# Reshaping the TensorE filler work between the first expert's slot picks and the second pair's placement

A Trainium2 kernel in raw Bass, reviewed for correctness before it was run.

## The reference

~~~python
import numpy as np
import jax
import jax.numpy as jnp
def _softmax(x, axis=-1):
    return jax.nn.softmax(x, axis=axis)
def _gelu(x):
    return jax.nn.gelu(x, approximate=True)
def _silu(x):
    return jax.nn.silu(x)
def _sigmoid(x):
    return jax.nn.sigmoid(x)
def _layernorm(x, axis=-1, eps=1e-05):
    m = jnp.mean(x, axis=axis, keepdims=True)
    v = jnp.var(x, axis=axis, keepdims=True)
    return (x - m) / jnp.sqrt(v + eps)
def _scatter_add(tgt, idx, src, axis=0):
    return tgt.at[idx].add(src)
def _segment_sum(src, seg, n):
    return jax.ops.segment_sum(src, seg, n)
kernel_name = 'mk_flamingo_gated_d1_seqx_r4_6940cc'
def setup_inputs(seed: int=0):
    np.random.seed(seed)
    _w = jnp.asarray
    def _rec_inputs():
        import jax
        import jax.numpy as jnp
        _rk = jax.random.key(seed)
        x = -0.0002928 + 1 * jax.random.normal(jax.random.fold_in(_rk, 1), (64, 128, 256), jnp.float32)
        _lenS = 128 - jax.random.randint(jax.random.fold_in(_rk, 7), (64,), 0, max(1, 128 // 4) + 1, jnp.int32)
        _lenS2 = 128 - jax.random.randint(jax.random.fold_in(_rk, 8), (64,), 0, max(1, 128 // 4) + 1, jnp.int32)
        _ctx_1024P = jax.random.normal(jax.random.fold_in(_rk, 11), (64, 16, 256), jnp.float32)
        _ctx_1024c = jax.random.dirichlet(jax.random.fold_in(_rk, 511), 0.3 * jnp.ones((16,), jnp.float32), (64, 128))
        _ctx_1024t = jnp.einsum('bsk,bkd->bsd', _ctx_1024c, _ctx_1024P)
        _ctx_1024t = _ctx_1024t * jax.lax.rsqrt(jnp.mean(jnp.square(_ctx_1024t)) + 1e-12) * 0.953939
        ctx_1024 = -1.39393e-06 + 0.999914 * (_ctx_1024t + 0.3 * jax.random.normal(jax.random.fold_in(_rk, 611), (64, 128, 256), jnp.float32))
        _validS = jnp.arange(128)[None, :] < _lenS[:, None]
        _validS2 = jnp.arange(128)[None, :] < _lenS2[:, None]
        _causal = jnp.tril(jnp.ones((128, 128), dtype=bool))
        mask_BxS2_ik0 = jnp.where(jnp.broadcast_to(_validS2[:, :], (64, 128)), 0, 1).astype(jnp.int32)
        _g = jax.random.normal(jax.random.fold_in(_rk, 9001), (2, 1), jnp.float32)
        _g = jnp.sign(_g) * jnp.maximum(jnp.abs(_g), 1.0) + (_g == 0) * 1.0
        g_xattn = _g[0]
        g_ffn = _g[1]
        return (x, ctx_1024, mask_BxS2_ik0, g_xattn, g_ffn)
    x, ctx_1024, mask_BxS2_ik0, g_xattn, g_ffn = _rec_inputs()
    def _L0_xattn_setup():
        import jax, jax.numpy as jnp
        import numpy as np
        NUM_HEADS = 16
        key = jax.random.key(seed)
        ks = jax.random.split(key, 10)
        B, S, D = (2, 512, 256)
        q = jax.random.normal(ks[0], (B, S, D), dtype=jnp.float32)
        k = jax.random.normal(ks[1], (B, S, D), dtype=jnp.float32)
        v = jax.random.normal(ks[2], (B, S, D), dtype=jnp.float32)
        mask = jax.random.randint(ks[3], (B, S), 0, 2, dtype=jnp.int32)
        scale = 0.02
        Wq = jax.random.normal(ks[4], (D, D), dtype=jnp.float32) * scale
        bq = jax.random.normal(ks[5], (D,), dtype=jnp.float32) * scale
        Wk = jax.random.normal(ks[6], (D, D), dtype=jnp.float32) * scale
        bk = jax.random.normal(ks[7], (D,), dtype=jnp.float32) * scale
        Wv = jax.random.normal(ks[8], (D, D), dtype=jnp.float32) * scale
        bv = jax.random.normal(ks[9], (D,), dtype=jnp.float32) * scale
        return {'q': q, 'k': k, 'v': v, 'mask': mask, 'Wq': Wq, 'bq': bq, 'Wk': Wk, 'bk': bk, 'Wv': Wv, 'bv': bv}
    _L0_xattn_all = _L0_xattn_setup()
    _L0_xattn_in = {k: v for k, v in _L0_xattn_all.items() if k in ('Wq', 'bq', 'Wk', 'bk', 'Wv', 'bv')}
    del _L0_xattn_all
    def _L0_ffn_setup():
        import jax, jax.numpy as jnp
        import numpy as np
        B, T, C, H, E = (4, 512, 256, 512, 8)
        CAPACITY_FACTOR = 1.0
        key = jax.random.key(seed)
        ks = jax.random.split(key, 5)
        scale = 0.02
        return {'x': jax.random.normal(ks[0], (B, T, C), dtype=jnp.float32), 'Wg': jax.random.normal(ks[1], (E, C), dtype=jnp.float32) * scale, 'W1': jax.random.normal(ks[2], (E, H, C), dtype=jnp.float32) * scale, 'W2': jax.random.normal(ks[3], (E, C, H), dtype=jnp.float32) * scale, 'W3': jax.random.normal(ks[4], (E, H, C), dtype=jnp.float32) * scale}
    _L0_ffn_all = _L0_ffn_setup()
    _L0_ffn_in = {k: v for k, v in _L0_ffn_all.items() if k in ('Wg', 'W1', 'W2', 'W3')}
    del _L0_ffn_all
    return {'x': x, 'ctx_1024': ctx_1024, 'mask_BxS2_ik0': mask_BxS2_ik0, 'g_xattn': g_xattn, 'g_ffn': g_ffn, 'L0_xattn_Wq': _L0_xattn_in['Wq'], 'L0_xattn_bq': _L0_xattn_in['bq'], 'L0_xattn_Wk': _L0_xattn_in['Wk'], 'L0_xattn_bk': _L0_xattn_in['bk'], 'L0_xattn_Wv': _L0_xattn_in['Wv'], 'L0_xattn_bv': _L0_xattn_in['bv'], 'L0_ffn_Wg': _L0_ffn_in['Wg'], 'L0_ffn_W1': _L0_ffn_in['W1'], 'L0_ffn_W2': _L0_ffn_in['W2'], 'L0_ffn_W3': _L0_ffn_in['W3']}
def reference(x, ctx_1024, mask_BxS2_ik0, g_xattn, g_ffn, L0_xattn_Wq, L0_xattn_bq, L0_xattn_Wk, L0_xattn_bk, L0_xattn_Wv, L0_xattn_bv, L0_ffn_Wg, L0_ffn_W1, L0_ffn_W2, L0_ffn_W3):
    import jax
    import jax.numpy as jnp
    def _L0_xattn_ref(q, k, v, mask, Wq, bq, Wk, bk, Wv, bv):
        import jax, jax.numpy as jnp
        import numpy as np
        NUM_HEADS = 16
        B, S, D = q.shape
        H = NUM_HEADS
        dh = D // H
        Qh = (q @ Wq + bq).reshape(B, S, H, dh)
        Kh = (k @ Wk + bk).reshape(B, S, H, dh)
        Vh = (v @ Wv + bv).reshape(B, S, H, dh)
        scores = jnp.einsum('bqhd,bkhd->bhqk', Qh, Kh) / jnp.sqrt(jnp.float32(10.0))
        scores = jnp.where(mask[:, None, None, :] == 0, jnp.float32(-1000000000.0), scores)
        probs = jax.nn.softmax(scores, axis=-1)
        out = jnp.einsum('bhqk,bkhd->bqhd', probs, Vh).reshape(B, S, D)
        return out
    def _L0_ffn_ref(x, Wg, W1, W2, W3):
        import jax, jax.numpy as jnp
        import numpy as np
        B, T, C, H, E = (4, 512, 256, 512, 8)
        CAPACITY_FACTOR = 1.0
        b, t, c = x.shape
        e = Wg.shape[0]
        n = b * t
        capacity = max(1, int(CAPACITY_FACTOR * n / e))
        x_flat = x.reshape(n, c)
        scores = (x_flat @ Wg.T).T
        top_vals, token_idx = jax.lax.top_k(scores, capacity)
        token_w = jax.nn.softmax(top_vals, axis=-1)
        xg = x_flat[token_idx]
        h = jax.nn.silu(jnp.einsum('eic,ehc->eih', xg, W1)) * jnp.einsum('eic,ehc->eih', xg, W3)
        y = jnp.einsum('eih,ech->eic', h, W2) * token_w[..., None]
        out = jnp.zeros_like(x_flat).at[token_idx.reshape(-1)].add(y.reshape(-1, c))
        return out.reshape(b, t, c)
    x = x + jnp.tanh(g_xattn[0]) * _L0_xattn_ref(_layernorm(x, axis=-1), ctx_1024, ctx_1024, mask_BxS2_ik0, L0_xattn_Wq, L0_xattn_bq, L0_xattn_Wk, L0_xattn_bk, L0_xattn_Wv, L0_xattn_bv)
    x = x + jnp.tanh(g_ffn[0]) * _L0_ffn_ref(_layernorm(x, axis=-1), L0_ffn_Wg, L0_ffn_W1, L0_ffn_W2, L0_ffn_W3)
    return x
_drawn_inputs = setup_inputs
def setup_inputs(seed=0):
    import zlib
    import numpy as np
    out = dict(_drawn_inputs(seed))
    spreads = {}
    factors = {'L0_xattn_Wq': 6.76,
     'L0_xattn_bq': 8.0,
     'L0_xattn_Wk': 6.787,
     'L0_xattn_bk': 8.0,
     'L0_xattn_bv': 3.638,
     'L0_ffn_Wg': 8.0,
     'L0_ffn_W1': 8.0,
     'L0_ffn_W2': 8.0,
     'L0_ffn_W3': 8.0}
    for name, (base, spread) in spreads.items():
        noise = np.random.default_rng([zlib.crc32(name.encode()), seed]).standard_normal(out[name].shape)
        drawn = base * np.exp(spread * noise) if base else spread * noise
        out[name] = jnp.asarray(drawn.astype(out[name].dtype))
    for name, factor in factors.items():
        out[name] = (out[name] * factor).astype(out[name].dtype)
    return out
~~~

## The kernel before

This version passed the check below.

Parts that the change does not touch are left out, as marked.

~~~python
from contextlib import ExitStack
import numpy as np
import concourse.bass as bass
from concourse import mybir
F32 = mybir.dt.float32
BF16 = mybir.dt.bfloat16
FP16 = mybir.dt.float16
F32R = mybir.dt.float32r
I32 = mybir.dt.int32
U32 = mybir.dt.uint32
ALU = mybir.AluOpType
ACT = mybir.ActivationFunctionType
AX_X = mybir.AxisListType.X
P = 128
D = 256
HEADS = 16
DH = 16
GB = 4
GT = GB * P
KD = D // P
VW = 32
EPS = 1e-5
MASKED = float(2 ** 30)
SCALE = 1.0 / float(np.sqrt(np.float32(10.0)))
E = 8
F = 512
ROW = D + E
HI, MID, LO = range(3)
Q_ROWS = [HI, HI, HI, MID, MID, LO]
K_ROWS = [HI, MID, LO, HI, MID, HI]
SPLIT = len(Q_ROWS) * DH
MASK_ROW, MAX_ROW = SPLIT, SPLIT + 1
A_K, B_K = SPLIT + 1, SPLIT + 3
MAGIC = 1597463007.0
Q_SENT, K_SENT = 16 * 6, 16 * 7
LN_OPS = 16
ROUNDS = 10
DVE_CUTS, ACT_CUTS = 3, 3
CUTS = DVE_CUTS + ACT_CUTS
SLOTS = CUTS * ROUNDS + 1
CHUNKS = P // E
BIG = 1e30
OT_AT = 2
R_AT, ST_AT = P, 2 * P
# ... lines 45 to 95 left out
def attention(nc, ctx, w, x, ctx_t, mask, g_x, wq, bq, wk, bk, wv, bv, wg_t, out, rows, scores_t,
              mask_bias):
    n_tok = x.shape[0]
    NB = n_tok // P
    NG = NB // GB
    def sb(name, shape, dt=F32):
        return ctx.enter_context(nc.sbuf_tensor(name, shape, dt))
    def sem(name):
        return ctx.enter_context(nc.semaphore(name))
    def bank(name, dt=F32):
        return ctx.enter_context(nc.psum_tensor(name, [P, 512], dt))
# ... lines 107 to 197 left out
    VIA_TILE = NG - 5
# ... lines 199 to 204 left out
    with nc.Block() as block:
        @block.sync
        def _(sp):
# ... lines 208 to 230 left out
            def stack_q(g):
# ... lines 232 to 234 left out
                for part, ready in ((HI, q_hi), (MID, q_mid), (LO, q_lo)):
                    sp.wait_ge(ready, g.times(2, 2))
                    for r, have in enumerate(Q_ROWS):
                        if have == part:
                            sp.dma_start(stacked(q_st[g.p], r), flat(q_part, part)).then_inc(s_q[g.p], 16)
            def stack_k(g):
# ... lines 241 to 246 left out
                for part, ready in ((HI, k_hi), (MID, k_mid), (LO, k_lo)):
                    sp.wait_ge(ready, g.times(2, 2))
                    for r, have in enumerate(K_ROWS):
                        if have == part:
                            sp.dma_start(stacked(k_st[g.p], r), flat(k_part, part)).then_inc(s_k[g.p], 16)
# ... lines 252 to 536 left out
        def _(dve):
# ... lines 538 to 584 left out
            def score_ends(g):
                if g.ok:
                    dve.wait_ge(r_out, g.times(1, 1))
                    dve.sem_inc(passed, 1)
                    at = g.times(1)
                    for i, op in enumerate((ALU.max, ALU.min)):
                        col = rm[:, i, at:at + 1] if isinstance(at, int) else rm[:, i, bass.ds(at, 1)]
                        dve.tensor_reduce(col, scores_of(g), AX_X, op, negate=(i == 1)).then_inc(rm_done, 1)
# ... lines 593 to 724 left out
        def _(pe):
            pe.wait_ge(w["s_id"], 2)
            def front(g, u):
                if not g.ok:
                    return
                i = u % 2
                ps = f_bank(g, i)
                if isinstance(g.k, int) and g.k + g.p == 0:
                    wait(pe, f_free[i], u // 2)
# ... lines 734 to 738 left out
                if u < 2:
                    pe.wait_ge(s_xn, g.times(4, 4))
                    for t in range(GB):
                        mm = pe.transpose(ps[:, t * P:(t + 1) * P], xn[:, t, u * P:(u + 1) * P], ident[:])
                elif u < 6:
                    wt, src = (wk_sb, c_t[g.p]) if u < 4 else (wq_sb, xn_t)
# ... lines 745 to 751 left out
                    for k in range(KD):
                        mm = pe.matmul(ps[:], wt[:, k, i * P:(i + 1) * P], src[:, k, :], start=(k == 0), stop=(k == KD - 1))
                else:
                    if isinstance(g.k, int):
                        pe.wait_ge(s_wv, 32)
                    for t in range(2):
                        tok = (2 * (u - 6) + t) * P
                        for k in range(KD):
                            mm = pe.matmul(ps[:, t * D:(t + 1) * D], c_t[g.p][:, k, tok:tok + P], wv_sb[:, k, :],
                                           start=(k == 0), stop=(k == KD - 1))
                mm.then_inc(f_done, 1)
            def scores(b, q):
# ... lines 764 to 770 left out
                for i in range(4):
                    h, tok = 4 * q + i, slice(b.j * P, (b.j + 1) * P)
                    mm = pe.matmul(a_ps[q % 2][:, i * P:(i + 1) * P], q_st[g.p][0:A_K, h, tok], k_st[g.p][0:A_K, h, tok],
                                   start=True, stop=True)
                mm.then_inc(a_done, 1)
            def scores_t_(b, q):
# ... lines 777 to 782 left out
                for i in range(4):
                    h, tok = 4 * q + i, slice(b.j * P, (b.j + 1) * P)
                    mm = pe.matmul(b_ps[q % 2][:, i * P:(i + 1) * P], k_st[g.p][0:B_K, h, tok], q_st[g.p][0:B_K, h, tok],
                                   start=True, stop=True)
                mm.then_inc(b_done, 1)
            def values(b, q, back):
# ... lines 789 to 797 left out
                for i in range(4):
                    h = 4 * q + i
                    mm = pe.matmul(pv_ps[VW * i:VW * (i + 1), q * P:(q + 1) * P], v_aug[b.group.p][:, b.j, h, :],
                                   p_t[b.s % 2][:, h, :], start=True, stop=True)
                if q == 3:
                    mm.then_inc(pv_done, 1)
# ... lines 804 to 823 left out
            def turns():
                pe.wait_ge(max_done, 4 * NB)
                pe.wait_ge(s_turn, 3)
                pe.wait_ge(s_again, 2)
                pe.matmul(a_ps[1][:, 0:P], expert_of[:], expert_of[:], start=True, stop=True)
                pe.matmul(a_ps[1][:, P:P + GB], row_of[:], in_turn[:], start=True, stop=True).then_inc(s_same_ps, 1)
            def spread_ends():
                pe.wait_ge(s_ends, 1)
                for i in range(2):
                    mm = pe.matmul(a_ps[0][:, i * P:(i + 1) * P], ends[:, i:i + 1].to_broadcast([P, P]), ident[:], start=True, stop=True)
                mm.then_inc(s_bcast, 1)
            def max_t(b):
# ... lines 836 to 897 left out
TRANS_AT = {0: 0, 2: 1, 3: 2, 5: 3}
SPLIT_AT = {1: 0, 3: 1, 5: 2}
PICK_RING = 4
FIND_CONSTS = 28
LEFT_AT, START_AT, DIFF_AT, Z_AT = 0, 1, P, 511
PAIR_OF = {1: 2, 3: 3}
def choose_and_run(nc, ctx, w, rows, scores_t, g_f, w1_t, w3_t, w2_t, out):
    n_tok = out.shape[0]
    CAP = n_tok // E
    ST = CAP // P
    T = n_tok // P
    TP = 2 * T
    EP = E // 2
    NG = n_tok // GT
    HT = CAP // 512
    SPAN = CAP // HT
    TT = SPAN // P
    FT = F // P
    TRANS = KD * HT
    HID = HT * FT
    def sb(name, shape, dt=F32):
        return ctx.enter_context(nc.sbuf_tensor(name, shape, dt))
    def sem(name):
        return ctx.enter_context(nc.semaphore(name))
# ... lines 922 to 947 left out
    idx_add = [sb(f"idx_add{p}", [P, ST], U32) for p in range(2)]
    gf_raw, gf, ones = sb("gf_raw", [P, 1]), sb("gf", [P, 1]), sb("ones3", [P, P])
    w1 = [sb(f"w1_{p}", [P, KD, F]) for p in range(2)]
    w3 = [sb(f"w3_{p}", [P, KD, F]) for p in range(2)]
# ... lines 952 to 954 left out
    x_lo = [sb(f"x_lo{p}", [P, KD, CAP], F32R) for p in range(2)]
    w_hi = [[sb(f"w{i}_hi{p}", [P, KD, F], F32R) for i in (1, 3)] + [sb(f"w2_hi{p}", [P, FT, D], F32R)] for p in range(2)]
    w_lo = [[sb(f"w{i}_lo{p}", [P, KD, F], F32R) for i in (1, 3)] + [sb(f"w2_lo{p}", [P, FT, D], F32R)] for p in range(2)]
    raw_s, e_s, sum_s, inv = sb("raw_s", [P, ST]), sb("e_s", [P, ST]), sb("sum_s", [P, 1]), sb("inv", [P, 1])
# ... lines 959 to 963 left out
    banks = [ctx.enter_context(nc.psum_tensor(f"bank{i}", [P, 512], F32)) for i in range(8)]
    tot_ps, bound_ps, th_ps = banks[0], banks[1], banks[2]
    t_ps, h1_ps, y_ps, h3_ps = banks[1:3], banks[3:5], banks[5:7], [banks[7], banks[0]]
    z_ps = y_ps[1][:, Z_AT:Z_AT + 1]
    mat_ps = [banks[7], banks[0], t_ps[1], t_ps[1]]
    later_ps = [h1_ps[0], h1_ps[1], h3_ps[1]]
    def pick_ps(n):
        if n < ST + TT:
            return banks[3 + n % PICK_RING][:, 0:P + 1]
        i = n % ST if n >= 2 * ST else n - ST - TT
        b = later_ps[i // 3] if n >= 2 * ST else y_ps[i // 3]
        return b[:, (i % 3) * (P + 1):(i % 3 + 1) * (P + 1)]
    s_ts = sem("s_ts")
# ... lines 977 to 985 left out
    s_xg = [[sem(f"s_xg{p}_{h}") for h in range(HT)] for p in range(2)]
    w_hi_done, w_lo_done, x_hi_done = sem("w_hi_done"), sem("w_lo_done"), sem("x_hi_done")
    t_done, t_out = sem("t_done"), sem("t_out")
    s_raw, s_es, z_done, s_inv, s_wt = sem("s_raw"), sem("s_es"), sem("z_done"), sem("s_inv"), sem("s_wt")
# ... lines 990 to 1012 left out
    def gpsimd(pool):
# ... lines 1014 to 1040 left out
        c.link(pool.tensor_tensor(tile_diff[:], tile_diff[:], from_last[:], ALU.subtract))
        c.link(pool.iota(slot[:], [[1, CAP]], base=0, channel_multiplier=0, allow_small_or_imprecise_dtypes=True))
        c.link(pool.iota(slot_of[:], [[P, ST]], base=0, channel_multiplier=1, allow_small_or_imprecise_dtypes=True))
        c.link(pool.memset(diff[:, :, P:P + 1], float(P)))
        for b in range(2):
            c.link(pool.affine_select(out=diff[:, :, P:P + 1], in_=diff[:, :, P:P + 1], compare_op=ALU.not_equal, fill=0.0,
                                      base=-T * b, pattern=[[0, EP], [0, 1]], channel_multiplier=1))
        c.link(pool.memset(ones[:], 1.0))
        assert c.n == FIND_CONSTS
        def gather(e, halves):
# ... lines 1051 to 1077 left out
    def scalar(act):
# ... lines 1079 to 1087 left out
        def weights_hi(e, i):
            if e < E:
# ... lines 1090 to 1092 left out
                else:
                    wait(act, y_done, ST * (e - 1))
                act.activation(w_hi[e % 2][i][:], raw_w[e % 2][i][:], ACT.Copy).then_inc(w_hi_done, 1)
        def tokens_hi(e, i):
            if e < E:
                k, h = i % KD, i // KD
                act.wait_ge(t_done, TRANS * e + i + 1)
                wait(act, h3_done, HID * (e - 1))
                act.activation(x_hi[e % 2][:, k, h * SPAN:(h + 1) * SPAN], t_ps[i % 2][:, 0:SPAN], ACT.Copy).then_inc(x_hi_done, 1)
        def weigh(e):
            if e < E:
# ... lines 1104 to 1115 left out
        def y_copy(e, st):
            act.wait_ge(y_done, ST * e + st + 1)
            act.wait_ge(s_wt, e + 1)
            wait(act, s_add[st], 16 * e)
            act.activation(y[st][:], y_ps[st % 2][:, 0:D], ACT.Copy, scale=weight[e % 2][:, st:st + 1]).then_inc(y_out, 1)
        for r in range(ROUNDS):
            count_(r)
# ... lines 1123 to 1147 left out
    def vector(dve):
# ... lines 1149 to 1230 left out
        def list_of(e, h):
            if e < E:
                for i in range(HT):
                    wait(dve, s_xg[e % 2][i], 16 * TT * (e // 2))
                dve.wait_ge(s_pos, ST * e + (h + 1) * TT)
                cols = slice(h * TT, (h + 1) * TT)
                dve.tensor_copy(idx[e % 2][:, cols], pos[:, ST * e + h * TT:ST * e + (h + 1) * TT]).then_inc(s_idx, 1)
        def list_to_add(e):
            for st in range(ST):
                wait(dve, s_add[st], 16 * (e - 1))
            dve.tensor_copy(idx_add[e % 2][:], pos[:, ST * e:ST * (e + 1)]).then_inc(s_idx_add, 1)
        def weights_lo(e, i):
            if e < E:
                dve.wait_ge(w_hi_done, 3 * e + i + 1)
                if i < 2:
                    wait(dve, h3_done, HID * (e - 1))
                else:
                    wait(dve, y_done, ST * (e - 1))
                dve.tensor_tensor(w_lo[e % 2][i][:], raw_w[e % 2][i][:], w_hi[e % 2][i][:].bitcast(F32), ALU.subtract).then_inc(w_lo_done, 1)
        def tokens_lo(e, i):
            if e < E:
                k, h = i % KD, i // KD
                dve.wait_ge(x_hi_done, TRANS * e + i + 1)
                wait(dve, h3_done, HID * (e - 1))
                cols = slice(h * SPAN, (h + 1) * SPAN)
                dve.tensor_tensor(x_lo[e % 2][:, k, cols], t_ps[i % 2][:, 0:SPAN], x_hi[e % 2][:, k, cols].bitcast(F32),
                                  ALU.subtract).then_inc(t_out, 1)
        def raw(e):
            if e < E:
                for h in range(HT):
                    dve.wait_ge(s_xg[e % 2][h], 16 * TT * (e // 2 + 1))
                wait(dve, s_es, e)
                dve.tensor_copy(raw_s[:].unsqueeze(2), xg[e % 2][:, :, D + e:D + e + 1]).then_inc(s_raw, 1)
        def weights(e):
            dve.wait_ge(z_done, e + 1)
            dve.reciprocal(inv[:], z_ps).then_inc(s_inv, 1)
            dve.wait_ge(s_inv, e + 1)
            dve.wait_ge(s_gf, 1)
            wait(dve, y_out, ST * (e - 1))
            dve.tensor_scalar(weight[e % 2][:], e_s[:], inv[:, 0:1], gf[:, 0:1], ALU.mult, ALU.mult).then_inc(s_wt, 1)
        def gate(e, n):
            dve.wait_ge(h3_done, HID * e + n + 1)
            dve.wait_ge(silu_done, HID * e + n + 1)
            dve.tensor_tensor(act_h[n % 4][:], act_h[n % 4][:], h3_ps[n % 2][:, 0:SPAN], ALU.mult).then_inc(gate_done, 1)
        def product_lo(e, n):
            dve.wait_ge(hid_hi_done, HID * e + n + 1)
            if n % FT == 0:
                wait(dve, y_done, ST * (e - 1) + (n // FT + 1) * TT)
            dve.tensor_tensor(hid_lo[n // FT][:, n % FT, :], act_h[n % 4][:], hid_hi[n // FT][:, n % FT, :].bitcast(F32),
                              ALU.subtract).then_inc(hid_lo_done, 1)
        rank_tied(0)
        choose(0)
        place_slots(0)
        for h in range(HT):
            positions(0, range(h * TT, (h + 1) * TT))
            list_of(0, h)
        weights_lo(0, 0)
        weights_lo(0, 1)
        rank_tied(1)
        choose(1)
        place_slots(1)
        positions(1, range(0, TT))
        list_of(1, 0)
        tokens_lo(0, 0)
        tokens_lo(0, 1)
        weights_lo(0, 2)
        for e in range(E):
            lag = 2 if e == 0 else 1
            a = PAIR_OF.get(e)
            for n in range(HID):
                if (e, n) == (0, 2):
                    tokens_lo(0, 2)
                    tokens_lo(0, 3)
                    raw(0)
                gate(e, n)
                if a is not None and n == 5:
                    choose(a)
                if n > 0:
                    product_lo(e, n - 1)
                if e == 0 and n == 1:
                    positions(1, range(TT, TT + 3))
                if e == 0 and n == 2:
                    positions(1, range(TT + 3, ST))
                    list_of(1, 1)
                if n == (3 if e == 0 else 1):
                    weights(e)
                if n == 3:
                    list_to_add(e)
                if a is not None and n == 1:
                    rank_tied(a)
                if n - lag in SPLIT_AT:
                    weights_lo(e + 1, SPLIT_AT[n - lag])
            product_lo(e, HID - 1)
            raw(e + 1)
            if a is not None:
                place_slots(a)
            positions(e + 2, range(0, 3))
            tokens_lo(e + 1, 0)
            positions(e + 2, range(3, 6))
            tokens_lo(e + 1, 1)
            positions(e + 2, range(6, ST))
            for h in range(HT):
                list_of(e + 2, h)
            tokens_lo(e + 1, 2)
            tokens_lo(e + 1, 3)
    def tensor(pe):
        pe.wait_ge(w["s_ends"], 1)
        pe.matmul(bound_ps[:, 0:P], ends[:, 0:1].to_broadcast([P, P]), ident[:], start=True, stop=True).then_inc(s_bcast, 1)
        for r in range(ROUNDS):
            pe.wait_ge(s_cnt_d, DVE_CUTS * (r + 1))
            pe.matmul(tot_ps[:, 0:DVE_CUTS], same[:], cnt_d[:], start=True, stop=True)
            pe.wait_ge(s_cnt_a, ACT_CUTS * (r + 1))
            pe.matmul(tot_ps[:, DVE_CUTS:CUTS], same_act[:], cnt_a[:], start=True, stop=True).then_inc(s_tot, 1)
        pe.wait_ge(s_find, FIND_CONSTS)
        pe.wait_ge(s_pair, 1)
        pe.matmul(th_ps[0:TP, 0:2 * EP], parity[:].rearrange("p b t -> p (b t)"), by_pair[:].rearrange("p a i -> p (a i)"),
                  start=True, stop=True).then_inc(s_th_ps, 1)
        def left(a):
            pe.wait_ge(s_place, a + 1)
            pe.wait_ge(s_above, a + 1)
            if a > 1:
                pe.wait_ge(t_out, TRANS * (2 * a - 2))
            at = mat_ps[a][0:TP, LEFT_AT:LEFT_AT + 1]
            pe.matmul(at, ones_h[:], eighth[:], start=True, stop=False)
            pe.matmul(at, less_half[:], n_above[:, a:a + 1], start=False, stop=False)
            pe.matmul(at, less_before[:], place[:, a, P - 1:P], start=False, stop=True).then_inc(s_left, 1)
        def starts(a):
            pe.wait_ge(s_count, a + 1)
            pe.matmul(mat_ps[a][0:TP, START_AT:START_AT + 1], before[:], count[:, a, P - 1:P], start=True, stop=True)
            at = mat_ps[a][0:TP, DIFF_AT:DIFF_AT + P]
            pe.matmul(at, tile_diff[:], count[:, a, :], start=True, stop=False)
            pe.matmul(at, from_last[:], count[:, a, P - 1:P].to_broadcast([TP, P]), start=False, stop=True).then_inc(s_start, 1)
        def picks(e, sts):
            if e < E:
                a, rows_ = e // 2, slice((e % 2) * T, (e % 2 + 1) * T)
                for st in sts:
                    n = ST * e + st
                    if st == 0:
                        pe.wait_ge(s_begun, 2 * (a + 1))
                    if n < ST + TT:
                        wait(pe, s_pos, n - (PICK_RING - 1))
                    pe.matmul(pick_ps(n), begun[rows_, a, st * P:(st + 1) * P], diff[rows_, a, :],
                              start=True, stop=True).then_inc(s_pick, 1)
        def transposes(e, i):
            if e < E:
                k, h = i % KD, i // KD
                pe.wait_ge(s_xg[e % 2][h], 16 * TT * (e // 2 + 1))
                wait(pe, t_out, TRANS * e + i - 1)
                if i == 1 and e - 1 in PAIR_OF:
                    pe.wait_ge(s_begun, 2 * (PAIR_OF[e - 1] + 1))
                for t in range(TT):
                    mm = pe.transpose(t_ps[i % 2][:, t * P:(t + 1) * P], xg[e % 2][:, h * TT + t, k * P:(k + 1) * P], ident[:])
                mm.then_inc(t_done, 1)
        def total(e):
            pe.wait_ge(s_es, e + 1)
            wait(pe, y_out, ST * e)
            pe.matmul(z_ps, ones[:], sum_s[:], start=True, stop=True).then_inc(z_done, 1)
        def products(ps, e, i, f, h):
            passes_ = [(w_, x_, k) for k in range(KD) for w_, x_ in ((w_hi, x_hi), (w_hi, x_lo), (w_lo, x_hi))]
            for n, (w_, x_, k) in enumerate(passes_):
                mm = pe.matmul(ps[:, 0:SPAN], w_[e % 2][i][:, k, f], x_[e % 2][:, k, h * SPAN:(h + 1) * SPAN],
                               start=(n == 0), stop=(n == len(passes_) - 1))
            return mm
        def first_products(f):
            for k in range(KD):
                pe.wait_ge(x_hi_done, k + 1)
                for i, (w_, x_) in enumerate(((w_hi, x_hi), (w_lo, x_hi), (w_hi, x_lo))):
                    if i == 2:
                        pe.wait_ge(t_out, k + 1)
                    mm = pe.matmul(h1_ps[0][:, 0:SPAN], w_[0][0][:, k, f], x_[0][:, k, 0:SPAN],
                                   start=(k + i == 0), stop=(k == KD - 1 and i == 2))
            return mm
        def hidden(e, n):
            h, f = n // FT, slice((n % FT) * P, (n % FT + 1) * P)
            if n == 0:
                pe.wait_ge(w_lo_done, 3 * e + 2)
                pe.wait_ge(s_pos, ST + TT if e == 0 else min(ST * (e + 2), ST * E))
            if e + n == 0:
                first_products(f).then_inc(h1_done, 1)
            if n % FT == 0:
                pe.wait_ge(t_out, TRANS * e + KD * (h + 1))
            wait(pe, silu_done, HID * e + n - 1)
            if e + n > 0:
                products(h1_ps[n % 2], e, 0, f, h).then_inc(h1_done, 1)
            wait(pe, gate_done, HID * e + n - 1)
            products(h3_ps[n % 2], e, 1, f, h).then_inc(h3_done, 1)
        def down(e, st):
            h, t = st // TT, slice((st % TT) * P, (st % TT + 1) * P)
            pe.wait_ge(hid_lo_done, HID * e + (h + 1) * FT)
            pe.wait_ge(w_lo_done, 3 * e + 3)
            if e == 0 and st == 0:
                pe.wait_ge(s_pos, 2 * ST)
            if st == 1:
                pe.wait_ge(s_inv, e + 1)
            wait(pe, y_out, ST * e + st - 1)
            passes_ = [(h_, w_, f) for f in range(FT) for h_, w_ in ((hid_hi, w_hi), (hid_hi, w_lo), (hid_lo, w_hi))]
            for n, (h_, w_, f) in enumerate(passes_):
                mm = pe.matmul(y_ps[st % 2][:, 0:D], h_[h][:, f, t], w_[e % 2][2][:, f, :], start=(n == 0), stop=(n == len(passes_) - 1))
            mm.then_inc(y_done, 1)
        def busy(ps, n):
            for _ in range(n):
                pe.matmul(ps[:, 0:512], same[:], slot[:, 0:512], start=True, stop=True)
        left(0)
        starts(0)
        picks(0, range(ST))
        busy(t_ps[1], 6)
        left(1)
        busy(t_ps[1], 2)
        starts(1)
        picks(1, range(0, TT))
        pe.wait_ge(s_begun, 4)
        transposes(0, 0)
        transposes(0, 1)
        pe.wait_ge(s_pos, ST + TT)
        busy(y_ps[1], 2)
        for e in range(E):
            a = PAIR_OF.get(e)
            for n in range(HID):
                if (e, n) == (0, 2):
                    transposes(0, 2)
                    transposes(0, 3)
                hidden(e, n)
                if e == 0 and n == 0:
                    picks(1, range(TT, TT + 3))
                if e == 0 and n == 1:
                    picks(1, range(TT + 3, ST))
                if n == (3 if e == 0 else 1):
                    if e == 0:
                        pe.wait_ge(s_pos, 2 * ST)
                    total(e)
                if a is not None and n == 3:
                    left(a)
                if a is not None and n == HID - 1:
                    starts(a)
            for st in range(ST):
                down(e, st)
                if st in TRANS_AT:
                    transposes(e + 1, TRANS_AT[st])
                if st == 0:
                    pe.wait_ge(silu_done, HID * e + HID - 1)
                    picks(e + 2, range(0, 3))
                if st == 1:
                    pe.wait_ge(silu_done, HID * e + HID)
                    picks(e + 2, range(3, 6))
                if st == 2:
                    pe.wait_ge(gate_done, HID * e + HID)
                    picks(e + 2, range(6, ST))
    with nc.Block() as block:
        @block.sync
        def _(sp):
            sync(sp)
        @block.gpsimd
        def _(pool):
            gpsimd(pool)
        @block.scalar
        def _(act):
            scalar(act)
        @block.vector
        def _(dve):
            vector(dve)
        @block.tensor
        def _(pe):
            tensor(pe)
def build(nc, x, ctx_t, mask, g_x, g_f, wq, bq, wk, bk, wv, bv, wg_t, w1_t, w3_t, w2_t, out):
    n_tok = x.shape[0]
    rows = nc.dram_tensor("rows_scratch", (n_tok, ROW), F32, kind="Internal").ap()
    scores_t = nc.dram_tensor("scores_scratch", (GB * E, n_tok // GB), F32, kind="Internal").ap()
    mask_bias = nc.dram_tensor("mask_scratch", (1, n_tok), BF16, kind="Internal").ap()
    with ExitStack() as whole:
        w = {"ident": whole.enter_context(nc.sbuf_tensor("ident", [P, P], F32)),
             "sc": whole.enter_context(nc.sbuf_tensor("sc", [P, n_tok // CHUNKS], F32)),
             "rm": whole.enter_context(nc.sbuf_tensor("rm", [P, 2, n_tok // GT], F32)),
             "nth": whole.enter_context(nc.sbuf_tensor("nth", [P, CUTS], F32)),
             "powers": whole.enter_context(nc.sbuf_tensor("powers", [P, ROUNDS], F32)),
             "steps": whole.enter_context(nc.sbuf_tensor("steps", [P, ROUNDS], F32)),
             "cuts": whole.enter_context(nc.sbuf_tensor("cuts", [P, SLOTS], F32)),
             "low": [whole.enter_context(nc.sbuf_tensor(f"low{i}", [P, 1], F32)) for i in range(2)],
             "ends": whole.enter_context(nc.sbuf_tensor("ends", [P, 2], F32)),
             "same": whole.enter_context(nc.sbuf_tensor("same", [P, P], FP16)),
             "same_act": whole.enter_context(nc.sbuf_tensor("same_act", [P, P], FP16)),
             "xg": [whole.enter_context(nc.sbuf_tensor(f"xg{p}", [P, n_tok // E // P, ROW], F32)) for p in range(2)],
             "s_id": whole.enter_context(nc.semaphore("s_id")),
             "s_ends": whole.enter_context(nc.semaphore("s_ends")),
             "s_cut": whole.enter_context(nc.semaphore("s_cut")),
             "s_low": whole.enter_context(nc.semaphore("s_low")),
             "s_top": whole.enter_context(nc.semaphore("s_top")),
             "s_sign": whole.enter_context(nc.semaphore("s_sign")),
             "s_scr": whole.enter_context(nc.semaphore("s_scr")),
             "s_row": [whole.enter_context(nc.semaphore(f"s_row{p}")) for p in range(2)],
             "rm_done": whole.enter_context(nc.semaphore("rm_done")),
             "passed": whole.enter_context(nc.semaphore("passed"))}
        with ExitStack() as ctx:
            attention(nc, ctx, w, x, ctx_t, mask, g_x, wq, bq, wk, bk, wv, bv, wg_t, out, rows, scores_t, mask_bias)
        with ExitStack() as ctx:
            choose_and_run(nc, ctx, w, rows, scores_t, g_f, w1_t, w3_t, w2_t, out)
_HEAD_MAJOR = ("L0_xattn_Wq", "L0_xattn_Wk", "L0_xattn_bq", "L0_xattn_bk")
def lay_out(inputs):
    a = {k: np.asarray(v) for k, v in inputs.items()}
    n = a["x"].shape[0] * a["x"].shape[1]
    def columns(m):
        lead = m.shape[:-1]
        m = m.reshape(*lead, P // DH, KD, DH)
        return np.moveaxis(m, (-3, -2, -1), (-1, -3, -2)).reshape(*lead, D)
    return {
        "x": a["x"].reshape(n, D),
        "ctx_t": a["ctx_1024"].reshape(n, D).T,
        "mask": a["mask_BxS2_ik0"],
        "g_x": a["g_xattn"],
        "g_f": a["g_ffn"],
        "wq": columns(a["L0_xattn_Wq"]),
        "bq": columns(a["L0_xattn_bq"]).reshape(KD, P).T,
        "wk": columns(a["L0_xattn_Wk"]),
        "bk": columns(a["L0_xattn_bk"]).reshape(KD, P).T,
        "wv": a["L0_xattn_Wv"],
        "bv": a["L0_xattn_bv"],
        "wg_t": a["L0_ffn_Wg"].T,
        "w1_t": a["L0_ffn_W1"].transpose(0, 2, 1),
        "w3_t": a["L0_ffn_W3"].transpose(0, 2, 1),
        "w2_t": a["L0_ffn_W2"].transpose(0, 2, 1),
    }
def kernel(**inputs):
    import concourse.bacc as bacc
    from concourse.bass_utils import run_bass_kernel_spmd
    shape = inputs["x"].shape
    nc = bacc.Bacc("TRN2", target_bir_lowering=False, num_devices=1)
    arrays, args = {}, []
    for name, a in lay_out(inputs).items():
        a = np.ascontiguousarray(a)
        arrays[f"in_{name}"] = a
        args.append(nc.dram_tensor(f"in_{name}", a.shape, mybir.dt.from_np(a.dtype), kind="ExternalInput").ap())
    out = nc.dram_tensor("out", (shape[0] * shape[1], D), F32, kind="ExternalOutput").ap()
    build(nc, *args, out)
    r = run_bass_kernel_spmd(nc, [arrays], core_ids=[0])
    return r.results[0]["out"].reshape(shape)
~~~

## The change

After the first expert's picks, TensorE has a gap before `left(1)` can start, and six dummy full-width matmuls filled it to keep the clock up. The new `busy_parts` fills the same gap with a mixture: six full-array float32r products on the first expert's weights, five pairs of 64-row products, and three sets of four 32-row products. The partial products go to different PSUM banks so that the row groups can overlap. Nothing reads the results, and real work later overwrites every bank used.

~~~diff
--- before.py
+++ after.py
@@ -1429,12 +1429,25 @@
             mm.then_inc(y_done, 1)
         def busy(ps, n):
             for _ in range(n):
                 pe.matmul(ps[:, 0:512], same[:], slot[:, 0:512], start=True, stop=True)
+        def busy_parts():
+            pe.wait_ge(w_hi_done, 1)
+            weights = w_hi[0][0]
+            for _ in range(6):
+                pe.matmul(y_ps[1][:, 0:P], weights[:, 0, 0:P], weights[:, 1, 0:P], start=True, stop=True)
+            for _ in range(5):
+                for i in range(2):
+                    rows_ = slice(64 * i, 64 * (i + 1))
+                    pe.matmul(y_ps[i][:, 0:P], weights[rows_, 0, 0:P], weights[rows_, 1, 0:P], start=True, stop=True)
+            for _ in range(3):
+                for i, ps in enumerate((y_ps[0], y_ps[1], t_ps[1], h3_ps[1])):
+                    rows_ = slice(32 * i, 32 * (i + 1))
+                    pe.matmul(ps[:, 0:P], ones[rows_, :], ones[rows_, :], start=True, stop=True)
         left(0)
         starts(0)
         picks(0, range(ST))
-        busy(t_ps[1], 6)
+        busy_parts()
         left(1)
         busy(t_ps[1], 2)
         starts(1)
         picks(1, range(0, TT))
~~~

## The check

The check is the build for the chip, then a run in the instruction-level simulator with its race detector on. The run must end, and the outputs must be finite and agree with the reference within bounds. The ways it can end:

A. it passes
B. a data race: two accesses to the same memory (SBUF, PSUM or DRAM) that nothing orders, a PSUM bank conflict among them
C. a semaphore race: a wait that different increments can meet, or an increment or clear that is not ordered with a wait and can change what the wait sees
D. deadlock or hang: instructions wait on each other for ever, whether the build finds the cycle, the simulator stops, or the run times out
E. NaN or inf turns up in an output or on the way
F. wrong values: finite, but they differ from the reference by more than the check allows
G. a read of memory that was never written or still holds another tile's data, or an access out of bounds
H. the build refuses the kernel: no space, an operand or instruction that the hardware rules do not allow, or a check of the builder such as low-precision accumulation
I. the chip stops the program with an error

## The review, before the run

The dimensions are n_tok = 8192, CAP = 1024, ST = 8, TT = 4, HT = 2. The filler's results are discarded. The questions are therefore which live data sits in its destination banks, and whether its operands are ready.

**Destination banks, `y_ps[0]` and `y_ps[1]` (highest risk).** `y_ps = banks[5:7]`. Until n = ST + TT, `pick_ps(n)` returns `banks[3 + n % PICK_RING][:, 0:P + 1]`, so picks rotate over banks 3 to 6. `picks(0, range(ST))` issues n = 0..7:
- n = 2 and n = 6 land in bank 5, which is `y_ps[0]`.
- n = 3 and n = 7 land in bank 6, which is `y_ps[1]`.

VectorE's `positions` consumes each pick and counts it in `s_pos`. The ring guard is `wait(pe, s_pos, n - (PICK_RING - 1))`. For n = 7 it asks for only `s_pos >= 4`, so picks 4 to 7 may all be unread when `picks(0, ...)` ends.

`busy_parts` runs next in TensorE's program. Its only wait is `pe.wait_ge(w_hi_done, 1)`. Its first six matmuls write `y_ps[1][:, 0:P]`, which is 128 of the 129 columns of pick 7. The 64-row loop then writes `y_ps[0][:, 0:P]`, over pick 6. Reusing bank 5 safely needs `s_pos >= 7`, and bank 6 needs `s_pos >= 8`.

**Could `w_hi_done` supply that order?** ScalarE raises it in `weights_hi(0, 0)`, which copies `raw_w` into `w_hi`. The visible parts show no dependence on `s_pos`, and a weight split has no reason for one. The dependency runs the other way: VectorE's `weights_lo(0, 0)` waits on `w_hi_done`, after both calls of `positions(0, ...)`. ScalarE can finish that copy before the picks are read, so the wait may already be met.

Nothing then orders VectorE's reads of picks 6 and 7 against TensorE's writes. The old filler wrote `t_ps[1]`, bank 2, outside the ring. The later `busy(y_ps[1], 2)` is preceded by `pe.wait_ge(s_pos, ST + TT)`, exactly the guard missing here. The Trainium skill's PSUM page says a TensorE write and a VectorE read of the same bank and quadrant collide, so this is also a bank conflict. If it only changed values, expert 0's last 256 positions would be at risk, and with them its gather list.

**TensorE against itself.** The last 64-row product uses rows 64–127 into bank 6. Two instructions later a 32-row product uses rows 32–63, also into bank 6. The same page warns that different row tiles must not write one bank at the same time. This is a secondary doubt.

**Other destination banks.** `t_ps[1]` is bank 2, which the old filler wrote at this point. `h3_ps[1]` is bank 0, which held `tot_ps`. Its last totals feed the thresholds that come before `left(0)`, and `left(1)` writes the bank only afterwards with its own `start=True`. Both look safe.

**Operands.** `w_hi[0][0]` is fully written by one activation before `w_hi_done` reaches 1. It is first rewritten for e = 2, behind `h3_done`. `ones` is covered by `pe.wait_ge(s_find, FIND_CONSTS)`. No unwritten read.

**Deadlock.** `left(1)` needs the second pair's placement, which VectorE reaches after `weights_lo(0, 0)` and `weights_lo(0, 1)`. Two counts of `w_hi_done` therefore had to come before `left(1)` in the old version as well. The new wait should add no cycle.

**Semaphore counts.** The filler increments nothing, so no later threshold moves.

**Build rules.** Both operands of each product share a dtype and a row range. Row starts are 0/32/64/96, each output is 128 fp32 columns in one bank, and `picks` already uses 64-row slices. Float32r on a row slice is a new form, a small risk.

**Least trusted place:** the first loop of `busy_parts` writing `y_ps[1]` straight after pick 7.

A 6%, B 84%, C 1%, D 2%, E 1%, F 3%, G 1%, H 2%, I 0%.

Forecast: B.

## The result

The version failed with a data race.

~~~text
PsumBankConflict: PSUM bank conflict (core 0): PE WRITE(bank6) and the earlier PE WRITE(bank6) both use PSUM bank 6, partitions 0-31, and nothing orders them: the earlier instruction is PE instruction #4088 and engine PE is only synchronized with PE instructions through #4084. PSUM collision: two Tensor Engine matmuls from different row tiles (stationary operands at SBUF partitions 0 and 64, tiling mode 64x128) write the same PSUM bank quadrant (partitions 0-127 and 0-127) without ordering. The PE array runs different row tiles of one tiling mode concurrently; on trn2 this is NRT error 1004 (PSUM_COLLISION) at 4 or more fp32 columns per matmul and silently wrong sums at 1-2 columns. Order the two with a semaphore wait, or put them on different banks. (neuron-cc's scheduler fences such pairs, in a pass concourse does not run; Tile serializes the accesses to each PSUM bank.)
Prior Instruction I-9815 :  PE Matmult wait:S[s_pos]>=4 out=[dt.float32@bank6_set:[[512, 128], [1, 129]]] in=[dt.float16@diff_set:[[516, 64], [1, 129]], dt.float16@begun_set+896:[[4096, 64], [1, 128]]] start_tensor_calc=True stop_tensor_calc=True tile_size=(64, 128) tile_position=(0, 0)  update:S[s_pick]++1
Current Instruction I-9824 :  PE Matmult out=[dt.float32@bank6_set:[[512, 128], [1, 128]]] in=[dt.float32r@w1_hi0_set+66048:[[1024, 64], [1, 128]], dt.float32r@w1_hi0_set+65536:[[1024, 64], [1, 128]]] start_tensor_calc=True stop_tensor_calc=True tile_size=(64, 128) tile_position=(64, 0) 
~~~

## The repair

A later version passed the same check. Against the failing version:

~~~diff
--- before.py
+++ after.py
@@ -1426,27 +1426,28 @@
             passes_ = [(h_, w_, f) for f in range(FT) for h_, w_ in ((hid_hi, w_hi), (hid_hi, w_lo), (hid_lo, w_hi))]
             for n, (h_, w_, f) in enumerate(passes_):
                 mm = pe.matmul(y_ps[st % 2][:, 0:D], h_[h][:, f, t], w_[e % 2][2][:, f, :], start=(n == 0), stop=(n == len(passes_) - 1))
             mm.then_inc(y_done, 1)
         def busy(ps, n):
             for _ in range(n):
                 pe.matmul(ps[:, 0:512], same[:], slot[:, 0:512], start=True, stop=True)
         def busy_parts():
             pe.wait_ge(w_hi_done, 1)
+            pe.wait_ge(s_pos, ST)
             weights = w_hi[0][0]
             for _ in range(6):
                 pe.matmul(y_ps[1][:, 0:P], weights[:, 0, 0:P], weights[:, 1, 0:P], start=True, stop=True)
             for _ in range(5):
                 for i in range(2):
                     rows_ = slice(64 * i, 64 * (i + 1))
-                    pe.matmul(y_ps[i][:, 0:P], weights[rows_, 0, 0:P], weights[rows_, 1, 0:P], start=True, stop=True)
+                    pe.matmul((y_ps[1], t_ps[0])[i][:, 0:P], weights[rows_, 0, 0:P], weights[rows_, 1, 0:P], start=True, stop=True)
             for _ in range(3):
-                for i, ps in enumerate((y_ps[0], y_ps[1], t_ps[1], h3_ps[1])):
+                for i, ps in enumerate((y_ps[0], y_ps[1], t_ps[0], t_ps[1])):
                     rows_ = slice(32 * i, 32 * (i + 1))
                     pe.matmul(ps[:, 0:P], ones[rows_, :], ones[rows_, :], start=True, stop=True)
         left(0)
         starts(0)
         picks(0, range(ST))
         busy_parts()
         left(1)
         busy(t_ps[1], 2)
         starts(1)
~~~

## Which parts matter

Each of these was run through the same check:

- only the part of the repair at lines 1435 to 1435 (from `weights = w_hi[0][0]`) of the failing version: passed the check
- only the part of the repair at lines 1441 to 1443 (from `pe.matmul(y_ps[i][:, 0:P], weights[rows_, 0, 0:P], weights[rows_, 1, 0`) of the failing version: failed with a data race ("PsumBankConflict: PSUM bank conflict (core 0): DVE READ(bank5) and the earlier PE WRITE(bank5) both use PSUM bank 5, partitions 0-31, and nothing orders them: the earlier instruction is PE instruction #4105 and engine DVE is only synchronized with PE instructions through #4087. Two engines may not access one 2048-byte PSUM bank within the same 32-partition quadrant at the same time, reads included and whether or not their bytes overlap (here partitions 0-127 on PE and 0-127 on DVE): the bank is one single-ported RAM per partition and the hardware does no")

## Why

**Fault.** `busy_parts` writes two banks of the pick ring without waiting for the picks in them to be consumed. It follows `picks(0, range(ST))` directly in TensorE's order, and its only wait is `pe.wait_ge(w_hi_done, 1)`.

`pick_ps(n)` returns `banks[3 + n % PICK_RING]` for these picks. Pick 6 therefore lies in bank 5, which is `y_ps[0]`, and pick 7 in bank 6, which is `y_ps[1]`.

**The prior instruction.** It has `begun_set+896`, and 896 = 7 × 128, so it is pick 7. It covers 64 partitions at `tile_position=(0, 0)`, since T = 64 and e = 0. Its own guard is `s_pos >= 7 - 3 = 4`, as the message prints.

That guard covers picks 0 to 3. If consecutive picks have consecutive numbers, pick 7 as #4088 makes pick 3 #4084, which is the printed limit of TensorE's knowledge.

**The current instruction.** It is the `i = 1` product of the 64-row loop: stationary offset 65536 = 64 × 1024, `tile_position=(64, 0)`, output `y_ps[1]`. The gap from I-9815 to I-9824 fits one wait, six full-array products and the first pair. That places it in the loop's first trip, provided the wait takes a number.

Both instructions are 64x128 row tiles, from partitions 0 and 64, and both write bank 6. The six full-array writes to bank 6 in between raised no report; they are a different tiling mode. The `i = 0` product writes bank 5 from the same row tile as pick 6.

**A second hazard, same missing order.** VectorE still has to read picks 6 and 7. The run with only the bank changes exposes this. Its message has VectorE synchronized through #4087, which is pick 6 by the same count.

Counting on, with the `w_hi_done` wait taking no number in this count (it may ride on a matmul, as pick 7's wait does), pick 7 is #4088, the six products are #4089 to #4094 and the ten 64-row products are #4095 to #4104. #4105 is then the first 32-row product, which writes `y_ps[0]`, bank 5. In the checker's order TensorE wrote over pick 6 before VectorE read it, so `w_hi_done` had already let the filler through.

**What the repair does.** `pe.wait_ge(s_pos, ST)` waits for count 8. VectorE has then read pick 7, so pick 7's matmul has also completed. One wait orders both the TensorE pair and the VectorE reads. Run alone, it passed. It cures the fault, because it adds the order that was missing.

The bank changes at lines 1441 to 1443 are not needed for the check and are not sufficient. Alone, they put the rows-64 product in `t_ps[0]` and so remove the first reported pair, but `y_ps` is still written too early. With the wait alone, the original banks pass the check: each bank receives only one row tile within each loop, though bank 6 takes rows 64–127 in one loop and rows 32–63, in another tiling mode, in the next.

**Not settled.** No run shows whether the bank changes help timing, or what values the failing version would have produced. The lines of `positions` are left out. That it raises `s_pos` once per pick, after the read, is inferred from the ring guard and the two messages.

## On a chip

Harm is likely: the Trainium skill's PSUM page reports error 1004 and wrong data when a TensorE write meets a VectorE read in one bank and quadrant, and even without that overlap an unread pick would be overwritten and spoil expert 0's token list. The same page measures error 1004 for two row tiles of one tiling mode in one bank at 4 or more columns. Whether pick 7 and the rows-64 product would overlap in time, with six full-array matmuls between them, is not shown.

## The review in hindsight

The letter, the missing order, bank 6 and pick 7 were right; the least trusted place named the first loop, while the printed write is in the second. The deciding step was the ring arithmetic: the guard for n = 7 "asks for only `s_pos >= 4`, so picks 4 to 7 may all be unread". The review's own requirement, "bank 6 needs `s_pos >= 8`", is the repair that passed alone.

The reported pair was a different one from those it described. It expected TensorE against VectorE, which appeared only in the run with the bank changes alone.

Its paragraph "TensorE against itself" paired the last 64-row product with a 32-row product. Those are two tiling modes, and the run with the wait alone shows that pair is not flagged. The measurement cited above is of one tiling mode, so what a chip does with that pair is not shown. It did note that "`picks` already uses 64-row slices", but only as reassurance about build rules. Setting pick 7's rows 0–63 beside the first `i = 1` product's rows 64–127, both in bank 6, would have given the printed pair.

Calling the later `pe.wait_ge(s_pos, ST + TT)` "exactly the guard missing here" was also loose. At this point TensorE has issued only eight picks, so by reading (not run) a wait for 12 could never be met.

## What to carry to other kernels

When filler matmuls move to other PSUM banks, list the last writer and the last reader of each bank, and find a wait that covers both; discarding the result does not make the write harmless. A ring guard of this kind covers only the slots it has already recycled, so after the last trip a full ring may still be unread. With partial-row matmuls, also compare row tiles with earlier matmuls in the same bank and quadrant, because two row tiles of one tiling mode need an order there even on one engine. Changing banks can remove the reported pair and leave the missing wait in place, as the run of that part alone shows.
